# A change to a kernel

A Trainium2 kernel in Tile. Each change is traced through the code before it is run; then its result is given, and at the end why.

## The inputs

From the reference program:

~~~python
kernel_name = 'mk_conv_preact_d2_conv_nchw512_53fb84'
~~~

The reference program's inputs, by name, type and shape:

~~~text
x: float32 [8, 512, 64, 64]
L0_conv_w_q: float32 [512, 512]
L0_conv_w_off1: float32 [64]
L0_conv_b_off1: float32 [64]
L0_conv_w_off2: float32 [2, 64]
L0_conv_w_kv: float32 [1024, 512]
L0_conv_w_out: float32 [512, 512]
L0_conv_b_out: float32 [512]
L1_conv_conv_w: float32 [32, 512]
L1_conv_conv_b: float32 [32]
L1_conv_dw_w: float32 [32, 1, 3, 3]
L1_conv_dw_b: float32 [32]
L1_conv_fc1_w: float32 [256, 1024]
L1_conv_fc1_b: float32 [256]
L1_conv_fc2_w: float32 [1024, 256]
L1_conv_fc2_b: float32 [1024]
L1_conv_de_w: float32 [32, 1, 3, 3]
L1_conv_de_b: float32 [32]
L1_conv_out_w: float32 [512, 32]
L1_conv_out_b: float32 [512]
~~~

## The kernel

This version passes the check below.

~~~python
from contextlib import ExitStack
import concourse.bass as bass
import concourse.tile as tile
from concourse import mybir
from concourse._compat import with_exitstack
from concourse.masks import make_identity
F32 = mybir.dt.float32
I32 = mybir.dt.int32
AF = mybir.ActivationFunctionType
ALU = mybir.AluOpType
AX = mybir.AxisListType
PSUM = bass.MemoryType.PSUM
DRAM = bass.MemoryType.DRAM
P = 128
B = 8
C = 512
NCC = C // P
HW = 64
N = HW * HW
TP = 512
NT = N // TP
NQ = TP // P
HEADS = 8
DH = 64
NK = 256
SCALE = 0.125
OFF_SCALE = 4.0
CB = 32
ROWS = 16
NB = NK + 32
EPS = 1e-5
V_WOFF1, V_BOFF1, V_BOUT, V_CONVB = 0, 1, 2, 6
V_DWW, V_DWB, V_DEW, V_DEB, V_OUTB, V_FC1B, V_OFF2 = 7, 16, 17, 26, 27, 31, 33
V_N = 37
K_GRP, K_BASE, K_GRPNO = 0, 128, 160
K_N = 176
LOGIT_MAX = 60.0
@with_exitstack
def kernel_body(
    ctx: ExitStack,
    tc: tile.TileContext,
    x: bass.AP,
    w_qT: bass.AP,
    w_kvT: bass.AP,
    w_outT: bass.AP,
    conv_wT: bass.AP,
    fc1_wT: bass.AP,
    fc2_wT: bass.AP,
    fc2_bias: bass.AP,
    out_wT: bass.AP,
    vecs: bass.AP,
    consts: bass.AP,
    out: bass.AP,
):
    nc = tc.nc
    xs = x.rearrange("b (cc p) n -> b p cc n", p=P)
    outs = out.rearrange("b (cc p) n -> b p cc n", p=P)
    cpool = ctx.enter_context(tc.tile_pool(name="cpool", bufs=1))
    esp = ctx.enter_context(tc.tile_pool(name="esp", bufs=4))
    t2 = ctx.enter_context(tc.tile_pool(name="t2", bufs=2))
    gp = ctx.enter_context(tc.tile_pool(name="gp", bufs=2))
    small = ctx.enter_context(tc.tile_pool(name="small", bufs=1))
    ps_s = ctx.enter_context(tc.tile_pool(name="ps_s", bufs=2, space=PSUM))
    ps_a = ctx.enter_context(tc.tile_pool(name="ps_a", bufs=1, space=PSUM))
    ps_mm = ctx.enter_context(tc.tile_pool(name="ps_mm", bufs=2, space=PSUM))
    dpool = ctx.enter_context(tc.tile_pool(name="dpool", bufs=2, space=DRAM))
    regions = [cpool.tile([P, NCC, N], F32, name=f"image{j}") for j in range(2)]
    spares = [cpool.tile([P, NCC, TP], F32, name=f"spare{j}") for j in range(2)]
    wbuf = cpool.tile([P, NCC, TP], F32, name="wbuf")
    wflat = wbuf.rearrange("p a n -> p (a n)")
    wout = cpool.tile([P, NCC, C], F32, name="wout")
    kt = cpool.tile([P, NCC, NK], F32, name="kt")
    vt = cpool.tile([P, 2, C], F32, name="vt")
    convw = cpool.tile([P, NCC, CB], F32, name="convw")
    outw = cpool.tile([P, C], F32, name="outw")
    fc2b = cpool.tile([P, NB], F32, name="fc2b")
    place = {b: b for b in range(B)}
    region = {b: b % 2 for b in range(B)}
    def spot(b, k):
        j = region[b]
        k %= NT + 1
        return spares[j] if k == NT else regions[j][:, :, k * TP : (k + 1) * TP]
    def x_tile(b, t):
        return spot(b, t + 1)
    def q_tile(b, t):
        return spot(b, t)
    def out_tile(b, t):
        return spot(b, t - 1)
    ident = cpool.tile([P, P], F32, name="ident")
    make_identity(nc, ident)
    cst = cpool.tile([P, K_N], F32, name="cst")
    nc.sync.dma_start(cst, consts)
    vec = cpool.tile([P, V_N], F32, name="vec")
    nc.sync.dma_start(vec, vecs)
    nhalf = cpool.tile([P, NCC], F32, name="nhalf")
    nc.vector.memset(nhalf, -0.5)
    sel = cpool.tile([P, NCC, DH], F32, name="sel")
    nc.vector.memset(sel, 0.0)
    for hp in range(NCC):
        nc.vector.memset(sel[:, hp, hp::NCC], 1.0)
    fold = cpool.tile([P, CB], F32, name="fold")
    nc.vector.tensor_add(fold, ident[:, 0:CB], ident[:, CB : 2 * CB])
    for j in range(2, 4):
        nc.vector.tensor_add(fold, fold, ident[:, j * CB : (j + 1) * CB])
    bounds = cpool.tile([P, B, NCC], F32, name="bounds")
    def load_wq():
        nc.sync.dma_start(wbuf, w_qT.rearrange("(cc p) o -> p cc o", p=P))
    def load_wkv(part):
        wv = w_kvT.rearrange("(cc p) o -> p cc o", p=P)
        nc.sync.dma_start(wbuf, wv[:, :, part * C : (part + 1) * C])
    def load_weights_late():
        nc.sync.dma_start(wout, w_outT.rearrange("(cc p) o -> p cc o", p=P))
        nc.sync.dma_start(convw, conv_wT.rearrange("(cc p) o -> p cc o", p=P))
        nc.sync.dma_start(outw, out_wT)
        nc.sync.dma_start(fc2b, fc2_bias)
    def col(k, n=1):
        return vec[:, k : k + n]
    def drain(*gens):
        for gen in gens:
            for _ in gen:
                pass
    def new_stats(which, b):
        return small.tile([P, NCC, NT, 6], F32, tag=f"st{which}", name=f"st{which}_{b}")
    def group_stats(st, which, b):
        nm = f"{which}_{b}"
        mv = small.tile([P, NCC, 2], F32, tag="mv", name=f"mv{nm}")
        for cc in range(NCC):
            nc.vector.bn_aggr(mv[:, cc, :], st[:, cc].rearrange("p t s -> p (t s)"))
        mean, var = mv[:, :, 0], mv[:, :, 1]
        yield None
        gps = ps_mm.tile([P, TP], F32, tag="mm", name=f"gps{nm}")
        nc.tensor.matmul(gps[:, :NCC], cst[:, K_GRP : K_GRP + P], mean, start=True, stop=True)
        gs = small.tile([P, 2, NCC], F32, tag=f"gs{which}", name=f"gs{nm}")
        nc.vector.tensor_copy(gs[:, 0], gps[:, :NCC])
        dv = small.tile([P, NCC], F32, tag="dv", name=f"dv{nm}")
        nc.vector.tensor_sub(dv, mean, gs[:, 0])
        nc.vector.tensor_mul(dv, dv, dv)
        nc.vector.tensor_add(dv, dv, var)
        yield None
        gps2 = ps_mm.tile([P, TP], F32, tag="mm", name=f"gpsb{nm}")
        nc.tensor.matmul(gps2[:, :NCC], cst[:, K_GRP : K_GRP + P], dv, start=True, stop=True)
        ve = small.tile([P, NCC], F32, tag="ve", name=f"ve{nm}")
        nc.vector.tensor_scalar_add(ve, gps2[:, :NCC], EPS)
        nc.gpsimd.tensor_tensor(gs[:, 1], ve, nhalf, ALU.pow)
        yield None
        return gs
    both_pools = ((t2, "t2"), (gp, "g"))
    def load_x(b, order=range(NT)):
        for t in order:
            nc.sync.dma_start(x_tile(b, t), xs[place[b]][:, :, t * TP : (t + 1) * TP])
    def norm_x(b, st, order=range(NT)):
        for t in order:
            for cc in range(NCC):
                nc.vector.bn_stats(st[:, cc, t, :], x_tile(b, t)[:, cc, :])
                yield None
    def project_q(b, st, mq, qd, pools):
        gs = yield from group_stats(st, 0, b)
        qd_px = qd.rearrange("(g h p j) d -> h p g (j d)", g=HEADS, p=P, j=2)
        def normalise(t):
            xt = x_tile(b, t)
            for cc in range(NCC):
                nc.gpsimd.tensor_scalar(
                    xt[:, cc, :],
                    xt[:, cc, :],
                    gs[:, 0, cc : cc + 1],
                    gs[:, 1, cc : cc + 1],
                    ALU.subtract,
                    ALU.mult,
                )
        def by_pixel(t, k, bank=(ps_a, "pa")):
            h, ch = divmod(k, 2)
            px = q_tile(b, t)[:, :, 2 * P * h : 2 * P * (h + 1)].rearrange(
                "p c (n j) -> p c j n", j=2
            )
            pt = bank[0].tile([P, 2, 2 * P], F32, tag=bank[1], name=f"pqt_{b}_{t}_{k}")
            for j in range(2):
                for i in range(2):
                    nc.tensor.transpose(
                        pt[:, j, i * P : (i + 1) * P], px[:, 2 * ch + i, j, :], ident
                    )
            pool, tag = pools[k % len(pools)]
            qr = pool.tile([P, C], F32, tag=tag, name=f"qr_{b}_{t}_{k}")
            qr_out = qr.rearrange("p (g j d) -> p j g d", j=2, d=DH)
            qr_in = pt.rearrange("p j (g d) -> p j g d", d=DH)
            if k % 2:
                nc.vector.tensor_copy(qr_out, qr_in)
            else:
                nc.scalar.copy(qr_out, qr_in)
            nc.sync.dma_start(
                qd_px[2 * t + h, :, 4 * ch : 4 * ch + 4, :],
                qr.rearrange("p (g m) -> p g m", g=4),
            )
        normalise(0)
        yield None
        for t in range(NT):
            xt, qt = x_tile(b, t), q_tile(b, t)
            if t + 1 < NT:
                normalise(t + 1)
            for oc in range(NCC):
                pq = ps_mm.tile([P, TP], F32, tag="mm", name=f"pq_{b}_{t}_{oc}")
                for cc in range(NCC):
                    nc.tensor.matmul(
                        pq,
                        wbuf[:, cc, oc * P : (oc + 1) * P],
                        xt[:, cc, :],
                        start=(cc == 0),
                        stop=(cc == NCC - 1),
                    )
                nc.scalar.copy(qt[:, oc, :], pq)
                yield 4
                if t:
                    by_pixel(t - 1, oc)
                    yield 0.64
            if mq is not None:
                nc.vector.tensor_reduce(
                    mq[:, t, :], qt, axis=AX.X, op=ALU.max, apply_absolute_value=True
                )
        for q in range(NQ):
            by_pixel(NT - 1, q, ((ps_a, "pa"), (ps_mm, "mm"))[q % 2])
            yield 0.64
            if q % 2:
                yield None
    def sample(b, qd):
        while phase[0] == 0:
            yield None
        flat = spares[region[b]].rearrange("p a n -> p (a n)")
        qs = flat[:, : NCC * NK].rearrange("p (c k) -> p c k", c=NCC)
        feats = flat[:, NCC * NK :].rearrange("p (c k) -> p c k", c=NCC)
        for cc in range(NCC):
            grid = regions[region[b]][:, cc, :].rearrange("p (i r j k) -> p i r j k", i=16, r=4, k=4)
            nc.scalar.activation(
                qs[:, cc, :].rearrange("p (i j) -> p i j", i=16),
                grid[:, :, 0, :, 0],
                AF.Gelu,
                bias=col(V_BOFF1),
                scale=col(V_WOFF1),
            )
        yield None
        po = ps_mm.tile([P, TP], F32, tag="mm", name=f"po_{b}")
        for h in range(2):
            for hp in range(NCC):
                k = h * 16 + hp * 4
                nc.tensor.matmul(
                    po[:, k : k + 4],
                    qs[:, hp, h * P : (h + 1) * P],
                    col(V_OFF2, 4),
                    start=True,
                    stop=True,
                )
        pos = small.tile([P, 32], F32, tag="pos", name=f"pos_{b}")
        nc.scalar.activation(pos, po[:, :32], AF.Tanh)
        yield None
        nc.vector.scalar_tensor_tensor(
            pos, pos, OFF_SCALE, cst[:, K_BASE : K_BASE + 32], ALU.mult, ALU.add
        )
        nc.vector.tensor_scalar(pos, pos, 2.0 / 15.0, -1.0, ALU.mult, ALU.add)
        nc.vector.tensor_scalar(pos, pos, 1.0, float(HW), ALU.add, ALU.mult)
        nc.vector.tensor_scalar(pos, pos, -1.0, 0.5, ALU.add, ALU.mult)
        ci = small.tile([P, 32], I32, tag="ci", name=f"ci_{b}")
        nc.vector.tensor_copy(ci, pos)
        lo = small.tile([P, 32], F32, tag="lo", name=f"lo_{b}")
        wgt = small.tile([P, 2, 32], F32, tag="wgt", name=f"wgt_{b}")
        nc.vector.tensor_copy(lo, ci)
        nc.vector.tensor_tensor(wgt[:, 0, :], lo, pos, ALU.is_gt)
        nc.vector.tensor_sub(lo, lo, wgt[:, 0, :])
        nc.vector.tensor_scalar(lo, lo, 0.0, float(HW - 2), ALU.max, ALU.min)
        nc.vector.tensor_sub(wgt[:, 0, :], pos, lo)
        nc.vector.tensor_scalar_add(wgt[:, 1, :], wgt[:, 0, :], -1.0)
        nc.vector.scalar_tensor_tensor(wgt, wgt, -1.0, wgt, ALU.mult, ALU.max)
        nc.vector.tensor_scalar(wgt, wgt, -1.0, 1.0, ALU.mult, ALU.add)
        nc.vector.tensor_scalar_max(wgt, wgt, 0.0)
        lov = lo.rearrange("p (hg a) -> p hg a", a=2)
        wgtv = wgt.rearrange("p k (hg a) -> p k hg a", a=2)
        rowf = small.tile([P, 2, 16], F32, tag="rowf", name=f"rowf_{b}")
        wt = small.tile([P, 2, 16, 2], F32, tag="wt", name=f"wt_{b}")
        nc.vector.scalar_tensor_tensor(
            rowf[:, 0, :], cst[:, K_GRPNO : K_GRPNO + 16], float(N), lov[:, :, 0], ALU.mult, ALU.add
        )
        nc.vector.scalar_tensor_tensor(
            rowf[:, 0, :], lov[:, :, 1], float(HW), rowf[:, 0, :], ALU.mult, ALU.add
        )
        nc.vector.tensor_scalar_add(rowf[:, 1, :], rowf[:, 0, :], float(HW))
        for ky in range(2):
            for kx in range(2):
                nc.vector.tensor_mul(wt[:, ky, :, kx], wgtv[:, ky, :, 1], wgtv[:, kx, :, 0])
        row = small.tile([P, 2, 16], I32, tag="row", name=f"row_{b}")
        nc.vector.tensor_copy(row, rowf)
        held = []
        acc = [flat[:, h * C : (h + 1) * C].rearrange("p (g d) -> p g d", d=DH) for h in range(2)]
        def weigh(h, half, ky, g):
            i = h * HEADS + 4 * half
            w = wt[:, ky, i : i + 4, :].unsqueeze(3).to_broadcast([P, 4, 2, DH])
            a = acc[h][:, 4 * half : 4 * half + 4, :]
            nc.vector.tensor_mul(g, g, w)
            if ky == 0:
                nc.vector.tensor_add(a, g[:, :, 0, :], g[:, :, 1, :])
            else:
                nc.vector.tensor_add(a, a, g[:, :, 0, :])
                nc.vector.tensor_add(a, a, g[:, :, 1, :])
        def to_channels(h):
            pt = ps_mm.tile([P, TP], F32, tag="mm", name=f"pf_{b}_{h}")
            for cc in range(NCC):
                nc.tensor.transpose(
                    pt[:, cc * P : (cc + 1) * P],
                    acc[h][:, 2 * cc : 2 * cc + 2, :].rearrange("p g d -> p (g d)"),
                    ident,
                )
            nc.scalar.copy(
                feats[:, :, h * P : (h + 1) * P], pt.rearrange("p (c k) -> p c k", c=NCC)
            )
        steps = [(h, half, ky) for h in range(2) for half in range(2) for ky in range(2)]
        for n in range(len(steps) + 3):
            if n >= 3 and n % 4 == 2:
                to_channels((n - 3) // 4)
            if 2 <= n < len(steps) + 2:
                weigh(*steps[n - 2], held.pop(0))
            if n < len(steps):
                h, half, ky = steps[n]
                g = gp.tile([P, 4, 2, DH], F32, tag="g", name=f"g_{b}_{n}")
                for i in range(4):
                    k = h * HEADS + 4 * half + i
                    nc.gpsimd.indirect_dma_start(
                        g[:, i, :, :].rearrange("p j d -> p (j d)"),
                        None,
                        qd[:, :],
                        bass.IndirectOffsetOnAxis(ap=row[:, ky, k : k + 1], axis=0),
                    )
                held.append(g)
            yield None
            if n % 2:
                yield None
    def feats_of(b):
        flat = spares[region[b]].rearrange("p a n -> p (a n)")
        return flat[:, NCC * NK :].rearrange("p (c k) -> p c k", c=NCC)
    def project_k(b, mq):
        feats = feats_of(b)
        for oc in range(NCC):
            pk = ps_mm.tile([P, TP], F32, tag="mm", name=f"pk_{b}_{oc}")
            for cc in range(NCC):
                nc.tensor.matmul(
                    pk[:, :NK],
                    wbuf[:, cc, oc * P : (oc + 1) * P],
                    feats[:, cc, :],
                    start=(cc == 0),
                    stop=(cc == NCC - 1),
                )
            nc.scalar.mul(kt[:, oc, :], pk[:, :NK], SCALE)
        load_wkv(1)
        if mq is not None:
            mk = small.tile([P, 2, NCC], F32, tag="mk", name=f"mk_{b}")
            nc.vector.tensor_reduce(
                mk[:, 0, :], kt, axis=AX.X, op=ALU.max, apply_absolute_value=True
            )
            nc.vector.tensor_reduce(
                mk[:, 1, :], mq.rearrange("p t c -> p c t"), axis=AX.X, op=ALU.max
            )
            nc.vector.tensor_mul(bounds[:, b, :], mk[:, 0, :], mk[:, 1, :])
    def project_v(b):
        feats = feats_of(b)
        for h in range(2):
            pv = ps_mm.tile([P, TP], F32, tag="mm", name=f"pv_{b}_{h}")
            for cc in range(NCC):
                nc.tensor.matmul(
                    pv,
                    feats[:, cc, h * P : (h + 1) * P],
                    wbuf[:, cc, :],
                    start=(cc == 0),
                    stop=(cc == NCC - 1),
                )
            nc.scalar.copy(vt[:, h, :], pv)
    exps, sums = {}, {}
    def logits(b, t, hp):
        qt = q_tile(b, t)
        es = exps[b, t, hp] = []
        for kc in range(2):
            ps = ps_s.tile([P, 2, TP], F32, tag="s", name=f"ps_{b}_{t}_{hp}_{kc}")
            for a in range(2):
                r = DH * a
                nc.tensor.matmul(
                    ps[:, a, :],
                    kt[r : r + DH, hp, kc * P : (kc + 1) * P],
                    qt[r : r + DH, hp, :],
                    start=True,
                    stop=True,
                )
            e = esp.tile([P, 2, TP], F32, tag="es", name=f"es_{b}_{t}_{hp}_{kc}")
            nc.scalar.activation(e, ps, AF.Exp)
            es.append(e)
    def weighted_values(b, t, hp):
        es = exps.pop((b, t, hp))
        pa = ps_a.tile([P, TP], F32, tag="pa", name=f"pa_{b}_{t}_{hp}")
        for kc in range(2):
            for a in range(2):
                hd = 2 * hp + a
                nc.tensor.matmul(
                    pa[a * DH : (a + 1) * DH, :],
                    vt[:, kc, hd * DH : (hd + 1) * DH],
                    es[kc][:, a, :],
                    start=(kc == 0),
                    stop=(kc == 1),
                )
        nc.scalar.copy(q_tile(b, t)[:, hp, :], pa)
        sums[b, t, hp] = es
    def add_exps(b, t, hp):
        es = sums[b, t, hp]
        nc.vector.tensor_add(es[0], es[0], es[1])
    denominators, unscaled = {}, []
    def sum_exps(b, t, hp):
        e = sums.pop((b, t, hp))[0]
        if hp == 0:
            denominators[b, t] = ps_a.tile([P, TP], F32, tag="pn", name=f"pn_{b}_{t}")
        pn = denominators[b, t]
        for a in range(2):
            nc.tensor.matmul(
                pn[a * DH : (a + 1) * DH, :],
                sel[:, hp, :],
                e[:, a, :],
                start=(hp == 0),
                stop=(hp == NCC - 1),
            )
        if hp == NCC - 1:
            rn = small.tile([P, TP], F32, tag="rn", name=f"rn_{b}_{t}")
            nc.vector.reciprocal(rn, denominators.pop((b, t)))
            unscaled.extend((b, t, k, rn) for k in range(NCC))
    def scale_two():
        for _ in range(min(2, len(unscaled))):
            b, t, hp, rn = unscaled.pop(0)
            rb = small.tile([P, TP], F32, tag="rb", name=f"rb_{b}_{t}_{hp}")
            nc.vector.stream_shuffle(rb, rn, [hp] * 32)
            ao = q_tile(b, t)[:, hp, :]
            nc.vector.tensor_mul(ao, ao, rb)
    def load_residual(b, t, oc):
        nc.sync.dma_start(
            out_tile(b, t)[:, oc, :], xs[place[b]][:, oc, t * TP : (t + 1) * TP]
        )
    def project_out(b, t, oc, st):
        ao, xt = q_tile(b, t), out_tile(b, t)
        pp = ps_mm.tile([P, TP], F32, tag="mm", name=f"pp_{b}_{t}_{oc}")
        for hp in range(NCC):
            nc.tensor.matmul(
                pp,
                wout[:, hp, oc * P : (oc + 1) * P],
                ao[:, hp, :],
                start=(hp == 0),
                stop=(hp == NCC - 1),
            )
        nc.vector.scalar_tensor_tensor(
            xt[:, oc, :], pp, col(V_BOUT + oc), xt[:, oc, :], ALU.add, ALU.add
        )
        nc.vector.bn_stats(st[:, oc, t, :], xt[:, oc, :])
    def store(b, t):
        nc.sync.dma_start(outs[place[b]][:, :, t * TP : (t + 1) * TP], out_tile(b, t))
    def attention_max(b, t):
        qt = q_tile(b, t)
        for hp in range(NCC):
            pa = ps_a.tile([P, TP], F32, tag="pa", name=f"pa_{b}_{t}_{hp}")
            for a in range(2):
                hd, r = 2 * hp + a, DH * a
                nm = f"{b}_{t}_{hd}"
                ps = ps_s.tile([P, NQ, NK], F32, tag="s", name=f"ps_{nm}")
                for q in range(NQ):
                    nc.tensor.matmul(
                        ps[:, q, :],
                        qt[r : r + DH, hp, q * P : (q + 1) * P],
                        kt[r : r + DH, hp, :],
                        start=True,
                        stop=True,
                    )
                sm = small.tile([P, 2, NQ], F32, tag="sm", name=f"sm_{nm}")
                nc.vector.tensor_reduce(sm[:, 0, :], ps, axis=AX.X, op=ALU.max, negate=True)
                es = esp.tile([P, NQ, NK], F32, tag="es", name=f"es_{nm}")
                for q in range(NQ):
                    nc.scalar.activation(
                        es[:, q, :],
                        ps[:, q, :],
                        AF.Exp,
                        bias=sm[:, 0, q : q + 1],
                        accum_out=sm[:, 1, q : q + 1],
                    )
                nc.vector.reciprocal(sm[:, 1, :], sm[:, 1, :])
                nc.vector.tensor_mul(es, es, sm[:, 1, :].unsqueeze(2).to_broadcast([P, NQ, NK]))
                for kc in range(2):
                    pt = ps_mm.tile([P, TP], F32, tag="mm", name=f"pe_{nm}_{kc}")
                    for q in range(NQ):
                        nc.tensor.transpose(
                            pt[:, q * P : (q + 1) * P], es[:, q, kc * P : (kc + 1) * P], ident
                        )
                    et = t2.tile([P, TP], F32, tag="t2", name=f"et_{nm}_{kc}")
                    nc.vector.tensor_copy(et, pt)
                    nc.tensor.matmul(
                        pa[r : r + DH, :],
                        vt[:, kc, hd * DH : (hd + 1) * DH],
                        et,
                        start=(kc == 0),
                        stop=(kc == 1),
                    )
            nc.scalar.copy(qt[:, hp, :], pa)
    def layer1(b, st, add, place, v):
        w2 = {}
        for half in range(2):
            for oc, (pool, tag) in enumerate(both_pools):
                w2[half, oc] = pool.tile([P, 2 * NK], F32, tag=tag, name=f"w2_{b}_{half}_{oc}")
                nc.sync.dma_start(
                    w2[half, oc],
                    fc2_wT[oc * P : (oc + 1) * P, half * 2 * NK : (half + 1) * 2 * NK],
                )
        gs = yield from group_stats(st, 1, b)
        cw = small.tile([P, NCC, CB], F32, tag="cw", name=f"cw_{b}")
        nc.vector.tensor_mul(cw, convw, gs[:, 1].unsqueeze(2).to_broadcast([P, NCC, CB]))
        yield None
        py = [ps_mm.tile([P, TP], F32, tag="mm", name=f"py_{b}_{h}") for h in range(2)]
        for h in range(2):
            for cc in range(NCC):
                for rb in range(4):
                    nc.tensor.matmul(
                        py[h][rb * CB : (rb + 1) * CB, :],
                        cw[:, cc, :],
                        out_tile(b, 2 * rb + h)[:, cc, :],
                        start=(cc == 0),
                        stop=(cc == NCC - 1),
                    )
        y = wflat[:, : (ROWS + 1) * (HW + 1)].rearrange("p (r c) -> p r c", c=HW + 1)
        nc.vector.memset(y[:, :, 0:1], 0.0)
        nc.vector.memset(y[0:CB, 0:1, :], 0.0)
        for h in range(2):
            nc.scalar.copy(
                y[:, 1 + 8 * h : 9 + 8 * h, 1:], py[h].rearrange("p (r c) -> p r c", c=HW)
            )
        pb = ps_mm.tile([P, TP], F32, tag="mm", name=f"pb_{b}")
        for cc in range(NCC):
            for rb in range(4):
                nc.tensor.matmul(
                    pb[rb * CB : (rb + 1) * CB, 0:1],
                    cw[:, cc, :],
                    gs[:, 0, cc : cc + 1],
                    start=(cc == 0),
                    stop=(cc == NCC - 1),
                )
        yb = small.tile([P, 1], F32, tag="yb", name=f"yb_{b}")
        nc.vector.tensor_sub(yb, col(V_CONVB), pb[:, 0:1])
        nc.vector.tensor_scalar_add(y[:, 1:, 1:], y[:, 1:, 1:], yb)
        for rb in range(1, 4):
            nc.vector.tensor_copy(
                y[rb * CB : (rb + 1) * CB, 0, 1:], y[(rb - 1) * CB : rb * CB, ROWS, 1:]
            )
        w1 = [place[:, rb, :].rearrange("p (h o) -> p h o", h=2) for rb in range(4)]
        f1 = fc1_wT.rearrange("(k p) o -> p k o", p=P)
        for rb in range(4):
            nc.sync.dma_start(w1[rb], f1[:, 2 * rb : 2 * rb + 2, :])
        yield None
        o = (ROWS + 1) * (HW + 1)
        z = wflat[:, o : o + NK]
        z3 = z.rearrange("p (i j) -> p i j", j=32)
        for k in range(9):
            ki, kj = divmod(k, 3)
            yk = y[:, ki : ki + 15 : 2, kj : kj + 63 : 2]
            w = col(V_DWW + k)
            if k == 0:
                nc.vector.tensor_scalar(z3, yk, w, col(V_DWB), ALU.mult, ALU.add)
            else:
                nc.vector.scalar_tensor_tensor(z3, yk, w, z3, ALU.mult, ALU.add)
        yield None
        pz = ps_mm.tile([P, TP], F32, tag="mm", name=f"pz_{b}")
        for h in range(2):
            nc.tensor.transpose(pz[:, h * P : (h + 1) * P], z[:, h * P : (h + 1) * P], ident)
        o += NK
        zT = wflat[:, o : o + 2 * P].rearrange("p (h c) -> p h c", h=2)
        nc.vector.tensor_copy(zT, pz[:, : 2 * P].rearrange("p (h c) -> p h c", h=2))
        yield None
        ph = ps_mm.tile([P, TP], F32, tag="mm", name=f"ph_{b}")
        for k in range(8):
            rb, h = divmod(k, 2)
            j = k % 4
            nc.tensor.matmul(
                ph[j * CB : (j + 1) * CB, : 2 * P],
                zT[:, h, rb * CB : (rb + 1) * CB],
                w1[rb][:, h, :],
                start=(k < 4),
                stop=(k >= 4),
            )
        parts4 = z
        nc.scalar.copy(parts4, ph[:, : 2 * P])
        yield None
        pt = ps_mm.tile([P, TP], F32, tag="mm", name=f"pht_{b}")
        for oc in range(2):
            nc.tensor.matmul(
                pt[:, oc * CB : (oc + 1) * CB],
                parts4[:, oc * P : (oc + 1) * P],
                fold,
                start=True,
                stop=True,
            )
        hT = small.tile([P, 2, CB], F32, tag="hT", name=f"hT_{b}")
        for oc in range(2):
            nc.vector.tensor_scalar_add(
                hT[:, oc, :], pt[:, oc * CB : (oc + 1) * CB], col(V_FC1B + oc)
            )
        yield None
        pu = ps_mm.tile([P, TP], F32, tag="mm", name=f"pu_{b}")
        for n0, n, rbs in ((0, NK, 4), (NK, 32, 3)):
            for oc in range(2):
                for rb in range(rbs):
                    half, c0 = divmod(rb * NK + n0, 2 * NK)
                    nc.tensor.matmul(
                        pu[rb * CB : (rb + 1) * CB, n0 : n0 + n],
                        hT[:, oc, :],
                        w2[half, oc][:, c0 : c0 + n],
                        start=(oc == 0),
                        stop=(oc == 1),
                    )
        o += 2 * P
        u = wflat[:, o : o + 9 * 33].rearrange("p (i j) -> p i j", j=33)
        nc.vector.memset(u[:, :, 32:33], 0.0)
        nc.vector.memset(u[3 * CB :, 8:9, :], 0.0)
        for r, n in ((slice(0, 3 * CB), 9), (slice(3 * CB, P), 8)):
            nc.vector.tensor_tensor(
                u[r, :n, 0:32],
                pu[r, : n * 32].rearrange("p (i j) -> p i j", j=32),
                fc2b[r, : n * 32].rearrange("p (i j) -> p i j", j=32),
                ALU.add,
            )
        for h in range(2):
            for a in range(2):
                for c in range(2):
                    vk = v[:, h, :].rearrange("p (r c) -> p r c", c=HW)[:, a::2, c::2]
                    taps = [
                        (3 * wr + wc, dr, dc)
                        for wr, dr in (((2, 0), (0, 1)) if a else ((1, 0),))
                        for wc, dc in (((2, 0), (0, 1)) if c else ((1, 0),))
                    ]
                    for n, (k, dr, dc) in enumerate(taps):
                        uk = u[:, 4 * h + dr : 4 * h + dr + 4, dc : dc + 32]
                        w = col(V_DEW + k)
                        if n == 0:
                            nc.vector.tensor_scalar(vk, uk, w, col(V_DEB), ALU.mult, ALU.add)
                        else:
                            nc.vector.scalar_tensor_tensor(vk, uk, w, vk, ALU.mult, ALU.add)
            yield None
        products = [(h, oc, rb) for h in range(2) for oc in range(NCC) for rb in range(4)]
        for step in range(len(products)):
            room = 2 + step % 2
            done = []
            for i in range(min(room, len(products))):
                h, oc, rb = products.pop(0)
                pool, tag = ((ps_mm, "mm"), (ps_a, "pa"))[i == 0]
                po = pool.tile([P, TP], F32, tag=tag, name=f"po1_{b}_{h}_{oc}_{rb}")
                nc.tensor.matmul(
                    po,
                    outw[rb * CB : (rb + 1) * CB, oc * P : (oc + 1) * P],
                    v[rb * CB : (rb + 1) * CB, h, :],
                    start=True,
                    stop=True,
                )
                done.append((2 * rb + h, oc, po))
            for t, oc, po in done:
                add(b, t, oc, po)
            if not products:
                break
            yield None
    def add_in_place(b, t, oc, po):
        xt = out_tile(b, t)[:, oc, :]
        nc.vector.scalar_tensor_tensor(xt, po, col(V_OUTB + oc), xt, ALU.add, ALU.add)
        if oc == NCC - 1:
            store(b, t)
    def layer1_last(b, st, other):
        return layer1(b, st, add_in_place, spot(other, 0), wbuf[:, 0:2, :])
    parts = {}
    def add_in_dram(b, t, oc, po):
        k = parts[b] = parts.get(b, -1) + 1
        if k % 3 < 2:
            pool, tag = both_pools[k % 3]
            part = pool.tile([P, TP], F32, tag=tag, name=f"part_{b}_{t}_{oc}")
        else:
            part = spot(b, 0)[:, 2 + k // 3 % 2, :]
        nc.scalar.activation(part, po, AF.Identity, bias=col(V_OUTB + oc))
        nc.gpsimd.dma_start(
            outs[place[b]][:, oc, t * TP : (t + 1) * TP], part, accum_op=ALU.add
        )
    ROUNDS = NT * NCC
    phase = [1]
    LAG = NCC + 1
    names = [(b, t, hp) for b in range(B) for t in range(NT) for hp in range(NCC)]
    st1s, mqs = {}, {}
    def next_image(b):
        n = b + 1
        if b:
            free = spot(b - 1, 0)
            first = layer1(
                b - 1, st1s.pop(b - 1), add_in_dram, free, free[:, 0:2, :]
            )
            other = iter(())
            if n < B:
                st = new_stats(0, n)
                blocks = norm_x(n, st)
                other = ready_q(n, st)
            first_load, first_block = 6, 10
            loads = {first_load + 3 * t // 2: t for t in range(NT)}
            slot = 0
            while first:
                if next(first, "end") == "end":
                    first = None
                if n < B:
                    if slot in loads:
                        load_x(n, (loads[slot],))
                    if slot == max(loads) + 1:
                        load_wq()
                    if slot >= first_block and phase[0]:
                        for _ in range(5):
                            if blocks and next(blocks, "end") == "end":
                                blocks = None
                    if blocks is None:
                        next(other)
                slot += 1
                yield None
            yield from other
        if n < B:
            yield from sample(n, qds[n])
    qds = {}
    def ready_q(n, st):
        qds[n] = dpool.tile([N * HEADS, DH], F32, tag="qd", name=f"qd_{n}")
        mqs[n] = small.tile([P, NT, NCC], F32, tag=f"mq{n % 2}", name=f"mq_{n}")
        yield from project_q(n, st, mqs[n], qds[n], both_pools if n > 1 else both_pools[:1])
        load_wkv(0)
    with tc.manual_schedule():
        load_x(0, range(1))
        load_wq()
        load_x(0, range(1, NT))
        load_x(1)
        load_weights_late()
        st = new_stats(0, 0)
        drain(norm_x(0, st), ready_q(0, st))
        load_wq()
        st = new_stats(0, 1)
        drain(norm_x(1, st))
        other = ready_q(1, st)
        for step in sample(0, qds[0]):
            room = 7
            while room > 0:
                room -= next(other, 7) or 7
        drain(other)
        project_k(0, mqs.pop(0))
        project_v(0)
        load_wkv(0)
        logits(*names[0])
        for g in range(len(names) + LAG):
            b, r = divmod(g, ROUNDS)
            if r == 0 and b < B:
                beside = next_image(b)
                st1s[b] = new_stats(1, b)
            def fill(room):
                while room > 0:
                    done = next(beside, None)
                    if done is None:
                        break
                    room -= done
            if 0 <= g - 1 < len(names):
                sum_exps(*names[g - 1])
            if g < len(names):
                weighted_values(*names[g])
            if g + 1 < len(names):
                logits(*names[g + 1])
            if g < len(names):
                add_exps(*names[g])
            scale_two()
            phase[0] = 0
            if r >= LAG:
                fill(37)
            if g - LAG >= 0:
                ob, ot, oc = names[g - LAG]
                project_out(ob, ot, oc, st1s[ob])
                if oc == NCC - 1 and ob < B - 1:
                    store(ob, ot)
            k = g + 1 - LAG
            if 0 <= k < len(names) and k % NCC < 2:
                for oc in (2 * (k % NCC), 2 * (k % NCC) + 1):
                    load_residual(*names[k - k % NCC + oc])
            phase[0] = 1
            if r >= LAG - 1:
                fill(37)
            if b + 1 < B:
                if r == ROUNDS - 2:
                    drain(beside)
                    project_k(b + 1, mqs.pop(b + 1))
                if r == ROUNDS - 1:
                    project_v(b + 1)
        drain(layer1_last(B - 1, st1s.pop(B - 1), B - 2))
    halves = wflat[:, :P]
    nc.vector.memset(halves, 0.0)
    for r in (0, DH):
        nc.vector.memset(halves[r : r + DH, r : r + DH], 1.0)
    pf = ps_mm.tile([P, TP], F32, tag="mm", name="pf_bound")
    nc.tensor.matmul(
        pf[:, : B * NCC], halves, bounds.rearrange("p b c -> p (b c)"), start=True, stop=True
    )
    fl = small.tile([P, 2], F32, tag="fl", name="fl")
    nc.vector.tensor_reduce(fl[:, 0:1], pf[:, : B * NCC], axis=AX.X, op=ALU.max)
    nc.vector.tensor_scalar(fl[:, 1:2], fl[:, 0:1], LOGIT_MAX, None, ALU.is_gt)
    pc = ps_mm.tile([P, TP], F32, tag="mm", name="pf_count")
    ones = wflat[:, P : 2 * P]
    nc.vector.memset(ones, 1.0)
    nc.tensor.matmul(pc[:, 0:1], ones, fl[:, 1:2], start=True, stop=True)
    count = small.tile([P, 1], I32, tag="count", name="count")
    nc.vector.tensor_copy(count, pc[:, 0:1])
    large = nc.values_load(count[0:1, 0:1], min_val=0, max_val=P)
    with tc.If(large > 0):
        with tc.For_i(0, B, 1) as i:
            b = "m"
            place[b], region[b] = i, 0
            qd = dpool.tile([N * HEADS, DH], F32, tag="qd", name=f"qd_{b}")
            load_wq()
            load_x(b)
            st0, st1 = new_stats(0, b), new_stats(1, b)
            drain(norm_x(b, st0), project_q(b, st0, None, qd, both_pools), sample(b, qd))
            load_wkv(0)
            project_k(b, None)
            project_v(b)
            for t in range(NT):
                attention_max(b, t)
                for oc in range(NCC):
                    load_residual(b, t, oc)
                    project_out(b, t, oc, st1)
            drain(layer1_last(b, st1, 1))
def kernel(**inputs):
    import numpy as np
    import concourse.bacc as _bacc
    from concourse.bass_utils import run_bass_kernel_spmd as _run
    i = {k: np.asarray(v) for k, v in inputs.items()}
    f4 = np.float32
    def quad(a):
        return np.tile(a, (P // a.shape[0], 1))
    def cols(a):
        return a.reshape(-1, P).T
    off2 = np.zeros((P, 4), f4)
    off2[:DH, 0:2] = i["L0_conv_w_off2"].T
    off2[DH:, 2:4] = i["L0_conv_w_off2"].T
    vecs = np.concatenate(
        [
            quad(i["L0_conv_w_off1"][:, None]),
            quad(i["L0_conv_b_off1"][:, None]),
            cols(i["L0_conv_b_out"]),
            quad(i["L1_conv_conv_b"][:, None]),
            quad(i["L1_conv_dw_w"].reshape(CB, 9)),
            quad(i["L1_conv_dw_b"][:, None]),
            quad(i["L1_conv_de_w"].reshape(CB, 9)),
            quad(i["L1_conv_de_b"][:, None]),
            cols(i["L1_conv_out_b"]),
            cols(i["L1_conv_fc1_b"]),
            off2,
        ],
        axis=1,
    )
    fc2_wT = np.zeros((2 * P, 4 * NK + 32), f4)
    fc2_wT[:, : 4 * NK] = i["L1_conv_fc2_w"].T
    fc2_b = np.zeros(4 * NK + 32, f4)
    fc2_b[: 4 * NK] = i["L1_conv_fc2_b"]
    fc2_bias = np.repeat(np.stack([fc2_b[r * NK : r * NK + NB] for r in range(4)]), CB, axis=0)
    consts = np.zeros((P, K_N), f4)
    consts[:, K_GRP : K_GRP + P] = np.kron(np.eye(P // 16), np.full((16, 16), 1 / 16))
    p = np.arange(P)
    base = np.zeros((P, 2, HEADS, 2), f4)
    for h in range(2):
        base[:, h, :, 0] = (h * 8 + p // 16)[:, None]
    base[:, :, :, 1] = (p % 16)[:, None, None]
    consts[:, K_BASE : K_BASE + 32] = base.reshape(P, 32)
    consts[:, K_GRPNO : K_GRPNO + 16] = np.tile(np.arange(HEADS), 2)
    arrays = {
        "x": i["x"].reshape(B, C, N),
        "w_qT": i["L0_conv_w_q"].T,
        "w_kvT": i["L0_conv_w_kv"].T,
        "w_outT": i["L0_conv_w_out"].T,
        "conv_wT": i["L1_conv_conv_w"].T,
        "fc1_wT": i["L1_conv_fc1_w"].T,
        "fc2_wT": fc2_wT,
        "fc2_bias": fc2_bias,
        "out_wT": quad(i["L1_conv_out_w"].T),
        "vecs": vecs,
        "consts": consts,
    }
    arrays = {f"in_{k}_dram": np.ascontiguousarray(v) for k, v in arrays.items()}
    nc = _bacc.Bacc("TRN2", target_bir_lowering=False, num_devices=1)
    args = [
        nc.dram_tensor(k, v.shape, mybir.dt.from_np(v.dtype), kind="ExternalInput").ap()
        for k, v in arrays.items()
    ]
    args.append(nc.dram_tensor("out_dram", (B, C, N), F32, kind="ExternalOutput").ap())
    with tile.TileContext(nc) as tc:
        kernel_body(tc, *args)
    r = _run(nc, [arrays], core_ids=[0])
    return r.results[0]["out_dram"].reshape(B, C, HW, HW)
~~~

## The check

Each version is built for the chip and then run in the instruction-level simulator with its race detector on. The run must end, and the outputs must be finite and agree with the reference within bounds. A version can fail by a data race, a semaphore race, a deadlock, NaN or inf, wrong values, a read of memory that it has not written, or a refusal by the build. The simulator fills memory that was never written with NaN and refuses most reads of bytes that still belong to an earlier tile. Tile gives a tile its slot at its first write; tiles of one tag take their slots in the order in which the code first writes them, while other ready work may be reordered; a deadlock over slots is found when the kernel is built.

## Change 1, to the kernel above

~~~diff
--- before.py
+++ after.py
@@ -1,4 +1,5 @@
 from contextlib import ExitStack
+from itertools import chain, islice
 import concourse.bass as bass
 import concourse.tile as tile
 from concourse import mybir
@@ -159,7 +160,7 @@
         def normalise(t):
             xt = x_tile(b, t)
             for cc in range(NCC):
-                nc.gpsimd.tensor_scalar(
+                (nc.vector if b == t == 0 else nc.gpsimd).tensor_scalar(
                     xt[:, cc, :],
                     xt[:, cc, :],
                     gs[:, 0, cc : cc + 1],
@@ -332,20 +333,21 @@
     def feats_of(b):
         flat = spares[region[b]].rearrange("p a n -> p (a n)")
         return flat[:, NCC * NK :].rearrange("p (c k) -> p c k", c=NCC)
-    def project_k(b, mq):
+    def project_k(b, mq, w=None):
         feats = feats_of(b)
         for oc in range(NCC):
             pk = ps_mm.tile([P, TP], F32, tag="mm", name=f"pk_{b}_{oc}")
             for cc in range(NCC):
                 nc.tensor.matmul(
                     pk[:, :NK],
-                    wbuf[:, cc, oc * P : (oc + 1) * P],
+                    (w[cc // 2][:, cc % 2] if w else wbuf[:, cc])[:, oc * P : (oc + 1) * P],
                     feats[:, cc, :],
                     start=(cc == 0),
                     stop=(cc == NCC - 1),
                 )
             nc.scalar.mul(kt[:, oc, :], pk[:, :NK], SCALE)
-        load_wkv(1)
+        if w is None:
+            load_wkv(1)
         if mq is not None:
             mk = small.tile([P, 2, NCC], F32, tag="mk", name=f"mk_{b}")
             nc.vector.tensor_reduce(
@@ -355,7 +357,7 @@
                 mk[:, 1, :], mq.rearrange("p t c -> p c t"), axis=AX.X, op=ALU.max
             )
             nc.vector.tensor_mul(bounds[:, b, :], mk[:, 0, :], mk[:, 1, :])
-    def project_v(b):
+    def project_v(b, w=None):
         feats = feats_of(b)
         for h in range(2):
             pv = ps_mm.tile([P, TP], F32, tag="mm", name=f"pv_{b}_{h}")
@@ -363,7 +365,7 @@
                 nc.tensor.matmul(
                     pv,
                     feats[:, cc, h * P : (h + 1) * P],
-                    wbuf[:, cc, :],
+                    w[cc // 2][:, cc % 2] if w else wbuf[:, cc, :],
                     start=(cc == 0),
                     stop=(cc == NCC - 1),
                 )
@@ -495,7 +497,7 @@
                         stop=(kc == 1),
                     )
             nc.scalar.copy(qt[:, hp, :], pa)
-    def layer1(b, st, add, place, v):
+    def layer1(b, st, add, banks, place, v):
         w2 = {}
         for half in range(2):
             for oc, (pool, tag) in enumerate(both_pools):
@@ -637,13 +639,12 @@
                             nc.vector.scalar_tensor_tensor(vk, uk, w, vk, ALU.mult, ALU.add)
             yield None
         products = [(h, oc, rb) for h in range(2) for oc in range(NCC) for rb in range(4)]
-        for step in range(len(products)):
-            room = 2 + step % 2
+        while products:
             done = []
-            for i in range(min(room, len(products))):
+            for po in banks(f"po1_{b}_{len(products)}"):
+                if not products:
+                    break
                 h, oc, rb = products.pop(0)
-                pool, tag = ((ps_mm, "mm"), (ps_a, "pa"))[i == 0]
-                po = pool.tile([P, TP], F32, tag=tag, name=f"po1_{b}_{h}_{oc}_{rb}")
                 nc.tensor.matmul(
                     po,
                     outw[rb * CB : (rb + 1) * CB, oc * P : (oc + 1) * P],
@@ -654,16 +655,35 @@
                 done.append((2 * rb + h, oc, po))
             for t, oc, po in done:
                 add(b, t, oc, po)
-            if not products:
-                break
             yield None
-    def add_in_place(b, t, oc, po):
-        xt = out_tile(b, t)[:, oc, :]
-        nc.vector.scalar_tensor_tensor(xt, po, col(V_OUTB + oc), xt, ALU.add, ALU.add)
-        if oc == NCC - 1:
-            store(b, t)
+    def few_banks(name):
+        for i in range(2 + phase[0]):
+            pool, tag = ((ps_mm, "mm"), (ps_a, "pa"))[i == 0]
+            yield pool.tile([P, TP], F32, tag=tag, name=f"{name}_{i}")
+    def all_banks(name):
+        for i in range(2):
+            ps = ps_s.tile([P, 2, TP], F32, tag="s", name=f"{name}_{i}")
+            for a in range(2):
+                yield ps[:, a, :]
     def layer1_last(b, st, other):
-        return layer1(b, st, add_in_place, spot(other, 0), wbuf[:, 0:2, :])
+        odd = iter((k, cc) for k in range(1, NT) for cc in range(NCC))
+        def add(b, t, oc, po):
+            xt = out_tile(b, t)[:, oc, :]
+            o = outs[place[b]][:, oc, t * TP : (t + 1) * TP]
+            if oc % 2:
+                k, cc = next(odd)
+                part = spot(other, k)[:, cc, :]
+                nc.scalar.activation(part, po, AF.Identity, bias=col(V_OUTB + oc))
+                nc.gpsimd.dma_start(o, part, accum_op=ALU.add)
+            else:
+                nc.vector.scalar_tensor_tensor(xt, po, col(V_OUTB + oc), xt, ALU.add, ALU.add)
+                nc.sync.dma_start(o, xt)
+        return layer1(b, st, add, all_banks, spot(other, 0), wbuf[:, 0:2, :])
+    def store_odd(b, t):
+        for oc in range(1, NCC, 2):
+            nc.sync.dma_start(
+                outs[place[b]][:, oc, t * TP : (t + 1) * TP], out_tile(b, t)[:, oc, :]
+            )
     parts = {}
     def add_in_dram(b, t, oc, po):
         k = parts[b] = parts.get(b, -1) + 1
@@ -686,7 +706,7 @@
         if b:
             free = spot(b - 1, 0)
             first = layer1(
-                b - 1, st1s.pop(b - 1), add_in_dram, free, free[:, 0:2, :]
+                b - 1, st1s.pop(b - 1), add_in_dram, few_banks, free, free[:, 0:2, :]
             )
             other = iter(())
             if n < B:
@@ -694,6 +714,7 @@
                 blocks = norm_x(n, st)
                 other = ready_q(n, st)
             first_load, first_block = 6, 10
+            started = False
             loads = {first_load + 3 * t // 2: t for t in range(NT)}
             slot = 0
             while first:
@@ -708,8 +729,9 @@
                         for _ in range(5):
                             if blocks and next(blocks, "end") == "end":
                                 blocks = None
-                    if blocks is None:
+                    if blocks is None and (first is None or not started):
                         next(other)
+                        started = True
                 slot += 1
                 yield None
             yield from other
@@ -720,27 +742,38 @@
         qds[n] = dpool.tile([N * HEADS, DH], F32, tag="qd", name=f"qd_{n}")
         mqs[n] = small.tile([P, NT, NCC], F32, tag=f"mq{n % 2}", name=f"mq_{n}")
         yield from project_q(n, st, mqs[n], qds[n], both_pools if n > 1 else both_pools[:1])
-        load_wkv(0)
+        if n:
+            load_wkv(0)
     with tc.manual_schedule():
-        load_x(0, range(1))
+        load_x(0)
         load_wq()
-        load_x(0, range(1, NT))
         load_x(1)
+        wkv = [
+            [esp.tile([P, 2, C], F32, tag="es", name=f"wkv_{i}_{j}") for j in range(2)]
+            for i in range(2)
+        ]
+        for i in range(2):
+            for j in range(2):
+                w = w_kvT.rearrange("(cc p) o -> p cc o", p=P)
+                nc.sync.dma_start(wkv[i][j], w[:, 2 * j : 2 * j + 2, i * C : (i + 1) * C])
         load_weights_late()
         st = new_stats(0, 0)
-        drain(norm_x(0, st), ready_q(0, st))
-        load_wq()
-        st = new_stats(0, 1)
-        drain(norm_x(1, st))
-        other = ready_q(1, st)
+        drain(norm_x(0, st))
+        for n, step in enumerate(ready_q(0, st)):
+            if n == 3 * NCC:
+                st = new_stats(0, 1)
+                other = ready_q(1, st)
+                ahead = chain(norm_x(1, st), islice(other, 4))
+            if n >= 3 * NCC:
+                next(ahead, None)
+        drain(ahead)
         for step in sample(0, qds[0]):
             room = 7
             while room > 0:
                 room -= next(other, 7) or 7
+        project_k(0, mqs.pop(0), wkv[0])
+        project_v(0, wkv[1])
         drain(other)
-        project_k(0, mqs.pop(0))
-        project_v(0)
-        load_wkv(0)
         logits(*names[0])
         for g in range(len(names) + LAG):
             b, r = divmod(g, ROUNDS)
@@ -755,21 +788,21 @@
                     room -= done
             if 0 <= g - 1 < len(names):
                 sum_exps(*names[g - 1])
+            scale_two()
             if g < len(names):
                 weighted_values(*names[g])
             if g + 1 < len(names):
                 logits(*names[g + 1])
             if g < len(names):
                 add_exps(*names[g])
-            scale_two()
             phase[0] = 0
             if r >= LAG:
                 fill(37)
             if g - LAG >= 0:
                 ob, ot, oc = names[g - LAG]
                 project_out(ob, ot, oc, st1s[ob])
-                if oc == NCC - 1 and ob < B - 1:
-                    store(ob, ot)
+                if oc == NCC - 1:
+                    (store if ob < B - 1 else store_odd)(ob, ot)
             k = g + 1 - LAG
             if 0 <= k < len(names) and k % NCC < 2:
                 for oc in (2 * (k % NCC), 2 * (k % NCC) + 1):
@@ -819,6 +852,7 @@
                 for oc in range(NCC):
                     load_residual(b, t, oc)
                     project_out(b, t, oc, st1)
+                store_odd(b, t)
             drain(layer1_last(b, st1, 1))
 def kernel(**inputs):
     import numpy as np
~~~

### Trace

1. Hunks in order.
- Imports `chain`, `islice`.
- `normalise`: VectorE instead of GpSimd for b=0, t=0.
- `project_k`/`project_v`: optional weights `w`; `load_wkv(1)` is skipped when `w` is given.
- `layer1`: products take PSUM from `banks`. `few_banks` uses tags pa/mm with `2 + phase[0]` tiles; `all_banks` uses tag s, two banks per tile.
- `layer1_last`: odd oc goes through `spot(other, k)` and an accumulating DMA; even oc adds in place and stores. `store_odd` is new.
- `next_image`: `started` limits `next(other)` while `first` runs.
- `ready_q`: no `load_wkv(0)` for n=0.
- Prologue: four `wkv` tiles on tag es; the second `load_wq` and last `load_wkv(0)` are removed; norm and stats of image 1 are interleaved with Q of image 0.
- Main loop: `scale_two` moves up; `store_odd` is called for image 7 and in the fallback loop.

2. `normalise` on VectorE: operands are SBUF, all from partition 0, with two fp32 pointer scalars. `gs[:,1]` is written by GpSimd earlier in `group_stats`. Legal.

3. wbuf in the prologue. Does it hold the right weights at each read? `load_wq()` runs once. `ready_q(0)` no longer overwrites it, so Q of images 0 and 1 both read wq. K and V of image 0 read `wkv`. `wkv[i][j][:, c]` is cc=2j+c, which matches `w[cc // 2][:, cc % 2]`. `ready_q(1)` ends with `load_wkv(0)`, traced after its last wbuf read. `project_k(1)` at r=30 of b=0 reads that and loads part 1 for `project_v(1)`. `next_image(0)` runs no `layer1`, so nothing writes wbuf in between.

4. Tag es has 4 slots of 4096 bytes. The four `wkv` tiles fill them and are freed by `project_k(0)` and `project_v(0)`, traced before `logits(*names[0])`. No other prologue code uses esp, so no slot cycle arises.

5. Interleave count. `ready_q(0)` yields n=0,1,2 in `group_stats` and n=3 after `normalise(0)`. Then t=0 gives n=4..7, t=1..7 give 8 each (n=8..63), and the tail gives 64..69. At n=12 `new_stats(0, 1)` takes tag st0 (bufs=1); the readers of st0_0, the `bn_aggr` calls, were traced before n=0. `ahead` has 32+4 items: n=12..43 are `bn_stats`, and n=44..47 are the four items of `ready_q(1)`.

6. Does gs0 (tag gs0, one slot) of image 1 arrive while image 0 still needs its own? gs0_1 is first written at n=45 by `tensor_copy(gs[:, 0], ...)`. Tile t≥1 spans n=8t..8t+7, and `normalise(t + 1)` is traced before n=8t. So `normalise(6)` comes before n=40, but `normalise(7)` comes before n=48, after n=47. At n=45 the slot is still held by gs0_0, whose last reader, `normalise(7)` of image 0 on GpSimd, is not yet traced.

7. Follow the waits.
- n=45: the VectorE copy into gs0_1 needs gs0_0 released, which needs GpSimd `normalise(7)` of image 0.
- n=46: GpSimd `tensor_tensor(gs[:, 1], ve, nhalf, ALU.pow)` writes gs0_1. It depends on `ve`, which comes from gps2, dv and the n=45 copy.
- n=47: `normalise(0)` of image 1 goes to GpSimd, since `b == t == 0` is false for b=1, and reads gs0_1.
- Next step: `normalise(7)` of image 0, also on GpSimd.

The Trainium skill's page "PSUM — Partial Sum Buffer" states that the ScalarE, VectorE and GpSimd queues are strict FIFO. In traced order the pow sits ahead of `normalise(7)`, waits on the copy, and the copy waits on `normalise(7)`: a cycle.

8. Check of the count before relying on it. `project_q` loop, t=0: `yield 4` four times with no `by_pixel`, so n=4..7. t=1: oc0 gives 8,9, up to oc3 with 14,15. t=5 gives 40..47 and t=6 gives 48..55. `normalise(7)` is at the head of t=6, traced when n=48 is requested. In `ahead`, `norm_x` yields 32 times, called first at n=12, so the last is n=43. The call at n=44 exhausts it and runs `ready_q(1)` through `bn_aggr` to the first yield. n=45 is the gs write, n=46 the pow, n=47 the normalise. The count holds: the new gs is written three steps before the last read of the old one.

9. Can reordering break the cycle? Only hoisting `normalise(7)` of image 0 ahead of the pow would. Its inputs, x tile 7 and gs0_0, are ready early, so an automatic scheduler could do it. This block is inside `tc.manual_schedule()`, whose code is not printed. The name and the hand-placed yields point to trace order being issue order. Under that order the queues are: VectorE blocked at the copy, with gps holding one mm slot and the gps2 matmul on TensorE waiting on dv; GpSimd blocked at the pow. No engine can release gs0_0.

10. Other shared tags at that point. mv, dv and ve have their readers inside their own `group_stats`. mq0 and mq1 differ. qd_0 and qd_1 are separate DRAM tiles. None adds a fault.

11. `scale_two` moved ahead of `weighted_values`. Tile T's last `sum_exps` is at g=4T+4 and is followed by scaling of hp 0,1; hp 2,3 are scaled at 4T+5, before `project_out(names[4T])` at g=4T+5. All four `ao` copies were done by 4T+3. The order holds.

12. `few_banks` yields pa, mm and, in phase 1, a second mm, which fits mm's 2 slots. With 32 products the last call can allocate one tile that is never written before `break`; it takes no slot. `all_banks` puts row tiles rb=0,1 in the two separate banks of one s tile; 32/4 gives 8 full calls.

13. Last image. `odd` holds 28 entries for 16 uses, k=1..4 of region 0, apart from `spot(other, 0)` (fc1 weights). Image 6's out tiles there were stored earlier. `store_odd` writes the base for oc 1,3 before the accumulate is traced, on the same `outs` slices. `o` for even oc is written once. In the fallback, `other`=1 is region 1 and `store_odd` follows `project_out`.

14. `started` lets only the `bn_aggr` step of `ready_q(n)` run during `layer1`; the rest follows after `first` ends. gs0 of earlier images has no pending reader then.

15. Weighing. The weights, accumulation and PSUM changes close. The one fault is the one-slot tag gs0 in the prologue: image 1's stats tile is written at n=45 while image 0's is read at n=48, behind a GpSimd instruction that depends on the new tile. It is met first and is certain if trace order is kept; it vanishes only if GpSimd work is hoisted inside the manual schedule. The forecast is a slot deadlock found at build.

Verdict before the run: it deadlocks (chance of passing: 17 in 100).

### Result

The version deadlocked.

~~~text
DeadlockException: Deadlock detected!
Tile gs0_1_563 (needed by I-564, InstTensorCopy from kernel.py::135) is waiting for a slot of tag 'gs0' of pool 'small' (bufs=1); all of that tag's slots are held by gs0_0_187.
If the tiles on a line above must be live at the same time, raise bufs= for their tag or give some of them another tag.
  line 920, in kernel: with tile.TileContext(nc) as tc:
~~~

## Trying a fix

Steps 6 to 8 found this fault. The message's `gs0_1` waits at kernel.py line 135, the copy traced at n=45, for the single slot held by `gs0_0`, whose last reader arrives before n=48. The second stats tile must be written later; starting `ahead` four steps later supplies that without another buffer.

~~~diff
--- before.py
+++ after.py
@@ -761,9 +761,9 @@
         drain(norm_x(0, st))
         for n, step in enumerate(ready_q(0, st)):
-            if n == 3 * NCC:
+            if n == 4 * NCC:
                 st = new_stats(0, 1)
                 other = ready_q(1, st)
                 ahead = chain(norm_x(1, st), islice(other, 4))
-            if n >= 3 * NCC:
+            if n >= 4 * NCC:
                 next(ahead, None)
         drain(ahead)
~~~

With the start at n=16, the 32 `bn_stats` items fill n=16 to 47, and `gs0_1` is first written at n=49, after `normalise(7)` of image 0 is traced on the way to n=48. All 36 items end at n=51, inside the 70 steps. The remaining risk is a fault the build never reached: the last image's accumulating DMAs or the `started` pacing. Recounted, both close: blocks end at slot 22, layer 1 at slot 24. Chance of passing: 87 in 100.

The patched version passed the check.

The pass confirms the pacing: `gs0_1` is first written at n=49, after `normalise(7)` of image 0 is traced, so the patch cures the fault, though the patched version was not run on a chip. It starts the overlap four steps later. Only the `ready_q(1, st)` part had to move, so `norm_x(1, st)` could still start at n=12. No other hunk was tested alone.

## Why change 1 failed

The rule comes from the stated check and the message: a tag with bufs=1 passes to a new tile only after the last reader of the old one, and that reader must not wait for the new tile. The original kernel was protected by draining `ready_q(0, st)` before `ready_q(1, st)` began. That the `pow` is the blocking link on GpSimd is likely; the message does not name it.

On a chip. The build stops while the instructions are being ordered, so no program exists and nothing reaches a chip.

The trace in hindsight. Steps 5 to 8 decided it, and they hold: the count places the new tile's first write before the old tile's last read. Step 9 rested on the unprinted `tc.manual_schedule()` and guessed that trace order is kept; the deadlock fits that guess, since a hoisted `normalise(7)` would have released the slot. Step 12 is wrong in one harmless detail: layer 1's first product call falls at slot 11 in phase 0, so the calls take 2, 3, 2, 3 and so on, and the thirteenth takes the last two products. No tile is left unwritten. The patched version keeps the lines checked in steps 2 to 4 and 11 to 14, and its pass supports those closures as far as the check runs them.

To carry over. When a change interleaves two generators inside `tc.manual_schedule()` that allocate the same bufs=1 tag, count the yields to place the new tile's first write against the old tile's last read, and check whether that read is queued on an engine behind work that needs the new tile.
